# A change to a kernel

A Trainium2 kernel in Tile for eight cores. Each change is traced through the code before it is run; then its result is given, and at the end why.

## The inputs

From the reference program:

~~~python
kernel_name = 'mk_flamingo_gated_d2_seqx_r4_7fe27d'
~~~

The reference program's inputs, by name, type and shape, before any split over the cores:

~~~text
x: bfloat16 [32, 100, 256]
ctx_1024: bfloat16 [32, 361, 256]
g_xattn: bfloat16 [2]
g_ffn: bfloat16 [2]
L0_xattn_Q_weight: bfloat16 [256, 256]
L0_xattn_K_weight: bfloat16 [256, 256]
L0_xattn_V_weight: bfloat16 [256, 256]
L0_xattn_Q_A: bfloat16 [16, 256]
L0_xattn_Q_B: bfloat16 [256, 16]
L0_xattn_K_A: bfloat16 [16, 256]
L0_xattn_K_B: bfloat16 [256, 16]
L0_xattn_V_A: bfloat16 [16, 256]
L0_xattn_V_B: bfloat16 [256, 16]
L0_xattn_O_weight: bfloat16 [256, 256]
L0_ffn_gate_w: bfloat16 [8, 256]
L0_ffn_gate_b: bfloat16 [8]
L0_ffn_w1: bfloat16 [8, 1024, 256]
L0_ffn_b1: bfloat16 [8, 1024]
L0_ffn_w2: bfloat16 [8, 256, 1024]
L0_ffn_b2: bfloat16 [8, 256]
L1_ffn_w1: bfloat16 [1024, 256]
L1_ffn_b1: bfloat16 [1024]
L1_ffn_w2: bfloat16 [256, 1024]
L1_ffn_b2: bfloat16 [256]
L1_ffn_gamma: bfloat16 [256]
L1_ffn_beta: bfloat16 [256]
~~~

## The kernel

This version passes the check below.

~~~python
from contextlib import ExitStack
from concourse import mybir
import concourse.bass as bass
ET = mybir.EngineType
ALU = mybir.AluOpType
AF = mybir.ActivationFunctionType
AX = mybir.AxisListType
BF = mybir.dt.bfloat16
F16 = mybir.dt.float16
F32 = mybir.dt.float32
I32 = mybir.dt.int32
U32 = mybir.dt.uint32
CORES = ("core_a", "core_b", "hbm")
GROUPS = [list(range(8))]
T = 100
NB = 4
NT = T * NB
D = 256
H = 1024
NE = 8
KS = [(0, 128), (128, 128), (256, 105)]
SK = 361
EPS = 1e-5
RND = 1536.0
def input_shard_spec():
    return {
        "x": (CORES, None, None),
        "ctx_1024": (CORES, None, None),
        "L0_ffn_w1": (CORES, None, None),
        "L0_ffn_w2": (CORES, None, None),
        "L1_ffn_w1": (CORES, None),
        "L1_ffn_w2": (None, CORES),
    }
def kernel(tc, ins, outs):
    nc = tc.nc
    V, S, G, PE = nc.vector, nc.scalar, nc.gpsimd, nc.tensor
    with tc.sbuf_pool(name="sb", bufs=1) as sb, tc.sbuf_pool(name="wk", bufs=4) as wk:
        early = ExitStack()
        late = ExitStack()
        ps1 = ExitStack()
        ea = early.enter_context(tc.sbuf_pool(name="ea", bufs=1))
        pT = ps1.enter_context(tc.psum_pool(name="pT", bufs=3))
        pM = ps1.enter_context(tc.psum_pool(name="pM", bufs=3))
        pA = ps1.enter_context(tc.psum_pool(name="pA", bufs=1))
        def tpsum(dt):
            n = 512 if dt == F32 else 1024
            return pT.tile([128, n], dt, name="tp", tag="tp")
        def mpsum():
            return pM.tile([128, 512], F32, name="mm", tag="mm")
        small = pA.tile([128, 512], F32, name="small", tag="small")
        spare = pA.tile([128, 512], F32, name="spare", tag="spare")
        def apsum():
            return spare
        order = ExitStack()
        order.enter_context(tc.manual_schedule(engines={ET.PE, ET.Pool, ET.DVE, ET.Activation}))
        onesb = sb.tile([128, 128], BF, name="onesb")
        V.memset(onesb[:], 1.0)
        idb = sb.tile([128, 128], BF, name="idb")
        G.affine_select(out=idb[:], in_=onesb[:], compare_op=ALU.is_equal, fill=0.0, base=0, pattern=[[1, 128]], channel_multiplier=-1)
        cen = sb.tile([128, 2, D + 1], BF, name="cen")
        V.memset(cen[:, :, 0:D], -1.0 / D)
        V.memset(cen[:, :, D:D + 1], 1.0 / D)
        for k in range(2):
            G.affine_select(out=cen[:, k, k * 128:(k + 1) * 128], in_=cen[:, k, k * 128:(k + 1) * 128], compare_op=ALU.not_equal, fill=1.0 - 1.0 / D, base=0, pattern=[[1, 128]], channel_multiplier=-1)
        negh = sb.tile([128, 4], F32, name="negh")
        V.memset(negh[:], -0.5)
        onesf = sb.tile([128, 128], F32, name="onesf")
        V.memset(onesf[:], 1.0)
        cs = sb.tile([128, 33], F32, name="cs")
        V.memset(cs[:, 0:1], -200.0)
        xs = sb.tile([128, 2, 2 * NT], BF, name="xs")
        yTs = [sb.tile([128, 2, NT], BF, name=f"yT{i}") for i in range(3)]
        b1r = sb.tile([128, H], BF, name="b1r")
        hmT = [sb.tile([128, T], BF, name=f"hmT{i}") for i in range(3)]
        ld = nc.sync.dma_start
        xb = sb.tile([T, NB, D], BF, name="xb")
        w1n = ea.tile([128, 8, D], BF, name="w1n")
        w2n = ea.tile([128, 2, H], BF, name="w2n")
        w1s = ea.tile([128, D], BF, name="w1s")
        w2s = ea.tile([128, 2, 128], BF, name="w2s")
        cb = sb.tile([128, NB, 3, D], BF, name="cb")
        gts = sb.tile([128, 4], BF, name="gts")
        gw = sb.tile([8, D], BF, name="gw")
        gb = sb.tile([128, 8], BF, name="gb")
        b1n = sb.tile([8, H], BF, name="b1n")
        b2n = sb.tile([8, D], BF, name="b2n")
        gaB = sb.tile([128, D], BF, name="gaB")
        beB = sb.tile([128, D], BF, name="beB")
        b2B = sb.tile([128, D], BF, name="b2B")
        wqkvo, lA, lB, lBT = {}, {}, {}, {}
        for n in "QKV":
            lA[n] = ea.tile([128, D], BF, name="lA" + n)
            lBT[n] = ea.tile([128, D], BF, name="lBT" + n)
            V.memset(lA[n][:], 0.0)
            V.memset(lBT[n][:], 0.0)
        for n in "QKV":
            lB[n] = ea.tile([128, 2, 16], BF, name="lB" + n)
        def load_w(n):
            wqkvo[n] = ea.tile([128, 2, D], BF, name="w" + n)
            ld(out=wqkvo[n][:], in_=ins[f"L0_xattn_{n}_weight"].rearrange("(k p) e -> p k e", p=128))
        def load_lw(n):
            ld(out=lB[n][:], in_=ins[f"L0_xattn_{n}_B"].rearrange("(k p) r -> p k r", p=128))
            load_w(n)
            ld(out=lA[n][0:16, :], in_=ins[f"L0_xattn_{n}_A"][:, :])
        load_lw("Q")
        ld(out=xb[:], in_=ins["x"].rearrange("b t d -> t b d"))
        load_lw("K")
        ld(out=w1n[:], in_=ins["L0_ffn_w1"][0].rearrange("(a p) d -> p a d", p=128))
        ld(out=gts[:, 0:2], in_=ins["g_xattn"][:].partition_broadcast(128))
        ld(out=gts[:, 2:4], in_=ins["g_ffn"][:].partition_broadcast(128))
        load_lw("V")
        load_w("O")
        ld(out=w1s[:], in_=ins["L1_ffn_w1"][:, :])
        ld(out=w2s[:], in_=ins["L1_ffn_w2"].rearrange("(k p) h -> p k h", p=128))
        ld(out=gw[:], in_=ins["L0_ffn_gate_w"][:, :])
        ld(out=gb[:], in_=ins["L0_ffn_gate_b"][:].partition_broadcast(128))
        ld(out=w2n[:], in_=ins["L0_ffn_w2"][0].rearrange("(a p) d -> p a d", p=128))
        for t_, n in ((b1n, "L0_ffn_b1"), (b2n, "L0_ffn_b2")):
            ld(out=t_[:], in_=ins[n][:, :])
        V.memset(xs[:, :, NT:2 * NT], 0.0)
        V.memset(b1r[:], 0.0)
        for t_ in hmT:
            V.memset(t_[:], 0.0)
        ld(out=b1r[0:2, :], in_=ins["L1_ffn_b1"][:].partition_broadcast(2))
        for t_, n in ((gaB, "L1_ffn_gamma"), (beB, "L1_ffn_beta"), (b2B, "L1_ffn_b2")):
            ld(out=t_[:], in_=ins[n][:].partition_broadcast(128))
        G.memset(yTs[0][:], 0.0)
        for b in range(2):
            G.dma_start(out=cb[:, b, 0:2], in_=ins["ctx_1024"][b, 0:256].rearrange("(k p) e -> p k e", p=128))
        G.dma_start(out=cb[0:105, :, 2], in_=ins["ctx_1024"][:, 256:361].rearrange("b p e -> p b e"))
        for b in range(2, NB):
            G.dma_start(out=cb[:, b, 0:2], in_=ins["ctx_1024"][b, 0:256].rearrange("(k p) e -> p k e", p=128))
        def warm(n, pool=None):
            ps = (pool or apsum)()
            for _ in range(n):
                PE.matmul(ps[:, 0:128], onesb[:], onesb[:], start=True, stop=True)
        warm(24)
        wsend = ea.tile([128, 4, 1024], BF, name="wsend")
        wall = [sb.tile([128, 8, 1024], BF, name=f"wall{i}") for i in range(4)]
        asend = sb.tile([128, 2], F32, name="asend")
        aall = sb.tile([128, 8, 2], F32, name="aall")
        lsend = ea.tile([128, 512], BF, name="lsend")
        lw = sb.tile([128, 8, 512], BF, name="lw")
        mine = sb.tile([T, NB, D], BF, name="mine")
        coll = ExitStack()
        cc = coll.enter_context(tc.collective(replica_groups=GROUPS, shared_outs=[w[:] for w in wall] + [aall[:], lw[:]], sems=6))
        def send(dst, src, i):
            return cc.remote_dma_broadcast_einops(dst, src, remote_sem=cc.sems[i], repeat="R p f -> S p R f")
        xT = ea.tile([128, 2, NT], BF, name="xT")
        st = sb.tile([T, NB, 6], F32, name="bnst")
        mv0 = sb.tile([T, NB, 2], F32, name="mv0")
        r0 = sb.tile([T, NB], F32, name="r0")
        incs = [None] * 4
        def x_t(k):
            ps = tpsum(BF)
            for b in range(NB):
                PE.transpose(ps[:, b * T:(b + 1) * T], xb[:, b, k * 128:(k + 1) * 128], idb[0:T, 0:T])
            S.copy(xT[:, k], ps[:, 0:NT])
        def w1_part(half, cp):
            ps = tpsum(BF)
            for k in range(2):
                for i in range(4):
                    PE.transpose(ps[:, (k * 4 + i) * 128:(k * 4 + i + 1) * 128], w1n[:, half * 4 + i, k * 128:(k + 1) * 128], idb[:])
            cp(wsend[:, half], ps[:])
        def w2_part(dt_, cp):
            ps = tpsum(BF)
            for ht in range(8):
                PE.transpose(ps[:, ht * 128:(ht + 1) * 128], w2n[:, dt_, ht * 128:(ht + 1) * 128], idb[:])
            cp(wsend[:, 2 + dt_], ps[:])
        def send_w(i):
            incs[i] = send(wall[i][:], wsend[:, i], i)
        wc, lm = {}, {}
        def lora_t(n):
            ps = tpsum(BF)
            for k in range(2):
                PE.transpose(ps[0:16, k * 128:(k + 1) * 128], lB[n][:, k], idb[:])
            S.copy(lBT[n][0:16, :], ps[0:16, 0:256])
        def lora_m(n, add=True):
            lm[n] = mpsum()
            for k in range(2):
                if add:
                    PE.matmul(lm[n][:, k * 256:(k + 1) * 256], idb[:], wqkvo[n][:, k], start=True, stop=False)
                PE.matmul(lm[n][:, k * 256:(k + 1) * 256], lBT[n][:, k * 128:(k + 1) * 128], lA[n][:, :], start=not add, stop=True)
            wc[n] = ea.tile([128, 2, D], BF, name="wc" + n)
        rsB = ea.tile([128, 2, 128], BF, name="rsB")
        def lora_q():
            m = lm["Q"]
            rs = wk.tile([128, 2], F32, name="rs")
            for k in range(2):
                V.scalar_tensor_tensor(out=wc["Q"][:, k], in0=m[:, k * 256:(k + 1) * 256], scalar=1.0, in1=wqkvo["Q"][:, k], op0=ALU.mult, op1=ALU.add, accum_out=rs[:, k:k + 1])
            for k in range(2):
                V.tensor_scalar(rsB[:, k], onesb[:], rs[:, k:k + 1], -1.0 / D, ALU.mult, ALU.mult)
        def lora_kv(n):
            S.copy(wc[n][:].rearrange("p k e -> p (k e)"), lm[n][:])
        def prod(dst, l, r, extra=None):
            m = mpsum()
            for e in range(2):
                for f in range(2):
                    PE.matmul(m[:, e * 256:(e + 1) * 256], l[:, f, e * 128:(e + 1) * 128], r[:, f], start=(f == 0), stop=(f == 1 and extra is None))
                for f in range(2 if extra is not None else 0):
                    PE.matmul(m[:, e * 256:(e + 1) * 256], extra[:, f], r[:, f], start=False, stop=(f == 1))
            return lambda: S.copy(dst[:].rearrange("p k e -> p (k e)"), m[:])
        cT = [ea.tile([128, 2, SK], BF, name=f"cT{b}") for b in range(NB)]
        def ctx_t(b, cp):
            ps = tpsum(BF)
            for e in range(2):
                for kt, (k0, kn) in enumerate(KS):
                    PE.transpose(ps[:, e * 512 + k0:e * 512 + k0 + kn], cb[0:kn, b, kt, e * 128:(e + 1) * 128], idb[0:kn, 0:kn])
            cp(cT[b][:], ps[:].rearrange("p (e k) -> p e k", e=2)[:, :, 0:SK])
        Mw = ea.tile([128, 2, D], BF, name="Mw")
        qm = ea.tile([128, 2, NT], BF, name="qm")
        r16 = sb.tile([T, NB], F32, name="r16")
        r16n = sb.tile([T, NB], F32, name="r16n")
        tg = sb.tile([128, 4], F32, name="tg")
        ss = sb.tile([T, NB], F32, name="ss")
        at = [ea.tile([T, SK], BF, name=f"at{b}") for b in range(NB)]
        sm = {}
        def qm_k(k, cp):
            m = mpsum()
            for e in range(2):
                PE.matmul(m[:, 0:NT], Mw[:, e, k * 128:(k + 1) * 128], xT[:, e], start=(e == 0), stop=(e == 1))
            cp(qm[:, k], m[:, 0:NT])
        def score_mm(b):
            m = sm[b] = mpsum()
            for e in range(2):
                PE.matmul(m[0:T, 0:SK], qm[:, e, b * T:(b + 1) * T], cT[b][:, e], start=(e == 0), stop=(e == 1))
        def score_sm(b):
            m = sm[b]
            mx = wk.tile([T, 1], F32, name="mx")
            V.tensor_reduce(mx[:], m[0:T, 0:SK], AX.X, ALU.max)
            V.tensor_tensor(mx[:], mx[:], r16n[:, b:b + 1], ALU.mult)
            S.activation(at[b][:], m[0:T, 0:SK], AF.Exp, bias=mx[:], scale=r16[:, b:b + 1], accum_out=ss[:, b:b + 1])
        def score(b):
            score_mm(b)
            score_sm(b)
        def norm(b):
            sc = wk.tile([T, 1], F32, name="sc")
            V.reciprocal(sc[:], ss[:, b:b + 1])
            V.tensor_scalar(at[b][:], at[b][:], sc[:], tg[0:T, 0:1], ALU.mult, ALU.mult)
        def split(src, shape, name):
            hl = ea.tile([shape[0], 2] + shape[1:], BF, name=name)
            V.tensor_copy(hl[:, 0], src)
            V.tensor_tensor(hl[:, 1], src, hl[:, 0], ALU.subtract)
            return hl
        def gproj(l, r, name):
            m = mpsum()
            for f in range(2):
                for i in range(2):
                    for d in range(2):
                        PE.matmul(m[:, f * 8:(f + 1) * 8], l[:, d, f * 128:(f + 1) * 128], r[:, i, d], start=(i == 0 and d == 0), stop=(i == 1 and d == 1))
            return split(m[:, 0:16].rearrange("p (f e) -> p f e", f=2), [128, 2, 8], name)
        lora_t("Q")
        warm(5)
        lora_m("Q", add=False)
        lora_t("K")
        warm(3)
        lora_m("K")
        lora_q()
        lora_kv("K")
        x_t(0)
        x_t(1)
        warm(4)
        for b in range(NB):
            V.bn_stats(st[:, b], xb[:, b])
        prod(Mw, wc["Q"], wc["K"], rsB)()
        for b in range(NB):
            V.bn_aggr(mv0[:, b], st[:, b])
        G.tensor_scalar(r16[:], mv0[:, :, 1], float(D), D * EPS, ALU.mult, ALU.add)
        G.tensor_tensor(r16[:], r16[:], negh[0:T, :], ALU.pow)
        ctx_t(0, V.tensor_copy)
        ctx_t(1, V.tensor_copy)
        V.tensor_reduce(asend[:, 0:1], w1s[:], AX.X, ALU.add, apply_absolute_value=True)
        ctx_t(2, S.copy)
        S.activation(tg[:], gts[:], AF.Tanh)
        qm_k(0, S.copy)
        qm_k(1, V.tensor_copy)
        V.tensor_reduce(asend[:, 1:2], w2s[:].rearrange("p a b -> p (a b)"), AX.X, ALU.add, apply_absolute_value=True)
        ctx_t(3, S.copy)
        w1_part(0, V.tensor_copy)
        V.tensor_scalar(r16n[:], r16[:], -1.0, None, ALU.mult)
        lora_t("V")
        ps = tpsum(BF)
        for k in range(2):
            for f in range(2):
                PE.transpose(ps[:, (k * 2 + f) * 128:(k * 2 + f + 1) * 128], wqkvo["O"][:, f, k * 128:(k + 1) * 128], idb[:])
        woT = ea.tile([128, 2, D], BF, name="woT")
        S.copy(woT[:].rearrange("p k e -> p (k e)"), ps[:, 0:512])
        gwc = ea.tile([8, D], F32, name="gwc")
        gws = sb.tile([8, 1], F32, name="gws")
        gwh = ea.tile([8, 2, D], BF, name="gwh")
        gT = ea.tile([128, 2, 2, 8], BF, name="gT")
        score(0)
        score(1)
        V.tensor_reduce(gws[:], gw[:], AX.X, ALU.add)
        score(2)
        score_mm(3)
        lora_m("V")
        lora_kv("V")
        norm(0)
        score_sm(3)
        idh = sb.tile([128, 128], F16, name="idh")
        G.tensor_copy(idh[:], idb[:])
        triu = sb.tile([128, 128], BF, name="triu")
        G.affine_select(out=triu[:], in_=onesb[:], compare_op=ALU.is_gt, fill=0.0, base=0, pattern=[[1, 128]], channel_multiplier=-1)
        iot8 = sb.tile([128, 8], F32, name="iot8")
        G.iota(iot8[:], [[1, 8]], base=0, channel_multiplier=0, allow_small_or_imprecise_dtypes=True)
        iotp = sb.tile([128, NT], BF, name="iotp")
        G.iota(iotp[:], [[1, NT]], base=-200, channel_multiplier=0, allow_small_or_imprecise_dtypes=True)
        hold = sb.tile([1, 8], F32, name="hold")
        G.tensor_scalar(hold[:], gb[0:1, :], 1.0, None, ALU.mult)
        inc_a = send(aall[:], asend[:], 4)
        send_w(0)
        G.tensor_scalar(gws[:], gws[:], -1.0 / D, None, ALU.mult)
        G.tensor_scalar(gwc[:], gw[:], gws[:], 16.0, ALU.add, ALU.mult)
        G.tensor_copy(gwh[:, 0], gwc[:])
        G.tensor_tensor(gwh[:, 1], gwc[:], gwh[:, 0], ALU.subtract)
        x1 = sb.tile([T, NB, D], BF, name="x1")
        xc = sb.tile([T, NB, D + 1], BF, name="xc")
        s1 = sb.tile([T, NB], F32, name="s1")
        q1 = sb.tile([T, NB], F32, name="q1")
        nm1 = sb.tile([T, NB], F32, name="nm1")
        aT, ac, aps, acm = {}, {}, {}, {}
        def attn_t(b):
            ps = aps[b] = tpsum(BF)
            for kt, (k0, kn) in enumerate(KS):
                PE.transpose(ps[0:kn, kt * T:(kt + 1) * T], at[b][:, k0:k0 + kn], idb[0:T, 0:T])
        def attn_a(b):
            ps = aps[b]
            aT[b] = wk.tile([128, 3, T], BF, name="aT")
            V.tensor_copy(aT[b][:, 0:2].rearrange("p a b -> p (a b)"), ps[:, 0:2 * T])
            V.tensor_copy(aT[b][0:105, 2], ps[0:105, 2 * T:3 * T])
        def attn_b(b):
            m = acm[b] = mpsum()
            for e in range(2):
                for kt, (k0, kn) in enumerate(KS):
                    PE.matmul(m[:, e * T:(e + 1) * T], cb[0:kn, b, kt, e * 128:(e + 1) * 128], aT[b][0:kn, kt], start=(kt == 0), stop=(kt == 2))
        def attn_e(b):
            ac[b] = wk.tile([128, 2, T], BF, name="ac_")
            S.copy(ac[b][:].rearrange("p a b -> p (a b)"), acm[b][:, 0:2 * T])
        def att_l(b):
            n = 0
            for l, r in ((xT[:, :, b * T:(b + 1) * T], gT), (ac[b][:], ng)):
                for e in range(2):
                    PE.matmul(small[0:T, b * 16:(b + 1) * 16].rearrange("p (i e) -> p i e", i=2), l[:, e], r[:, :, e], start=(n == 0), stop=(n == 3))
                    n += 1
        Nw = ea.tile([128, 2, D], BF, name="Nw")
        def attn_c(b):
            m = mpsum()
            for e in range(2):
                PE.matmul(m[0:T, 0:D], ac[b][:, e], Nw[:, e], start=(e == 0), stop=(e == 1))
            V.scalar_tensor_tensor(out=x1[:, b], in0=m[0:T, 0:D], scalar=1.0, in1=xb[:, b], op0=ALU.mult, op1=ALU.add, accum_out=s1[:, b:b + 1])
            V.tensor_scalar(nm1[:, b:b + 1], s1[:, b:b + 1], -1.0 / D, None, ALU.mult)
        def attn_q(b):
            jk = wk.tile([T, D], BF, name="jk", bufs=2)
            S.activation(jk[:], x1[:, b], AF.Square, bias=nm1[:, b:b + 1], accum_out=q1[:, b:b + 1])
        mab = sb.tile([128, 2], F32, name="mab")
        sw = sb.tile([128, 2], F32, name="sw")
        qk = sb.tile([128, 2], F32, name="qk")
        asum = sb.tile([128, 2], F32, name="asum")
        qw = ea.tile([128, 2, D], BF, name="qw")
        def l1_a():
            cc.wait_inc(cc.sems[4], inc_a, acquire=[aall[:]])
            V.tensor_reduce(asum[:], aall[:].rearrange("p r c -> p c r"), AX.X, ALU.add)
            PE.matmul(small[:, 64:66], onesf[:], asum[:], start=True, stop=True)
        def l1_b1():
            V.tensor_scalar(mab[:], small[:, 64:66], 1.0 / (H * D), EPS, ALU.mult, ALU.max)
            V.reciprocal(sw[:], mab[:])
            V.tensor_scalar(qk[:], mab[:], tg[:, 3:4], None, ALU.mult)
        def l1_b2():
            V.tensor_scalar(qw[:, 0], w1s[:], sw[:, 0:1], 192.0, ALU.mult, ALU.add)
            V.tensor_scalar(qw[:, 1], w2s[:].rearrange("p a b -> p (a b)"), sw[:, 1:2], 192.0, ALU.mult, ALU.add)
            V.tensor_scalar(qw[:], qw[:], 191.0, 193.0, ALU.max, ALU.min)
        def l1_c():
            ps = pY.tile([128, 1024], BF, name="my", tag="my")
            for i in range(4):
                PE.transpose(ps[:, i * 128:(i + 1) * 128], qw[:, i // 2, (i % 2) * 128:(i % 2 + 1) * 128], idb[:])
            V.tensor_scalar(lsend[:], ps[:, 0:512], 192.0, None, ALU.subtract)
        psw = tpsum(BF)
        for k in range(2):
            for i in range(4):
                PE.transpose(psw[:, (k * 4 + i) * 128:(k * 4 + i + 1) * 128], w1n[:, 4 + i, k * 128:(k + 1) * 128], idb[:])
        attn_t(0)
        nw_e = prod(Nw, wc["V"], woT)
        attn_a(0)
        norm(1)
        attn_b(0)
        S.copy(wsend[:, 1, 0:512], psw[:, 0:512])
        norm(2)
        V.tensor_copy(wsend[:, 1, 512:1024], psw[:, 512:1024])
        send_w(1)
        nw_e()
        attn_e(0)
        attn_t(1)
        attn_a(1)
        norm(3)
        attn_c(0)
        attn_b(1)
        attn_t(2)
        attn_e(1)
        attn_a(2)
        attn_q(0)
        attn_c(1)
        attn_b(2)
        attn_e(2)
        attn_t(3)
        attn_a(3)
        ps = tpsum(BF)
        for i in range(2):
            for k in range(2):
                PE.transpose(ps[:, (i * 2 + k) * 8:(i * 2 + k + 1) * 8], gwh[:, i, k * 128:(k + 1) * 128], idb[0:8, 0:8])
        V.tensor_copy(gT[:].rearrange("p i k e -> p (i k e)"), ps[:, 0:32])
        attn_q(1)
        attn_c(2)
        attn_b(3)
        attn_e(3)
        uT = gproj(wqkvo["O"], gT, "uT")
        attn_q(2)
        attn_c(3)
        attn_q(3)
        ng = gproj(wc["V"], uT, "ng")
        l1_a()
        w2_part(0, V.tensor_copy)
        send_w(2)
        for b in range(NB):
            att_l(b)
        l1_b1()
        r1 = sb.tile([T, NB], F32, name="r1")
        lg = sb.tile([T, NB, 8], F32, name="lg")
        lg4 = small[0:T, 0:64].rearrange("p (b i e) -> p b i e", b=NB, i=2)
        m8 = sb.tile([T, NB, 8], F32, name="m8")
        i8 = sb.tile([T, NB, 8], U32, name="i8")
        tg1 = sb.tile([128, 1], F32, name="tg1")
        Gm = sb.tile([128, NB, 2, D], BF, name="Gm")
        def gate_a(lo, hi):
            G.tensor_scalar(r1[:, lo:hi], q1[:, lo:hi], D * EPS, None, ALU.add)
            G.tensor_tensor(r1[:, lo:hi], r1[:, lo:hi], negh[0:T, lo:hi], ALU.pow)
            V.tensor_copy(lg[:, lo:hi], lg4[:, lo:hi, 1])
            V.tensor_tensor(lg[:, lo:hi], lg[:, lo:hi], lg4[:, lo:hi, 0], ALU.add)
        def gate_b(lo, hi):
            V.tensor_tensor(lg[:, lo:hi], lg[:, lo:hi], r1[:, lo:hi].unsqueeze(2).to_broadcast([T, hi - lo, 8]), ALU.mult)
            V.tensor_tensor(lg[:, lo:hi], lg[:, lo:hi], gb[0:T].unsqueeze(1).to_broadcast([T, hi - lo, 8]), ALU.add)
            for b in range(lo, hi):
                V.max(out=m8[:, b], in_=lg[:, b])
            for b in range(lo, hi):
                V.max_index(out=i8[:, b], in_max=m8[:, b], in_values=lg[:, b])
        gm = {}
        def gmat(b):
            m = gm[b] = mpsum()
            for d in range(2):
                for kt, (k0, kn) in enumerate(KS):
                    PE.matmul(m[:, d * 256:(d + 1) * 256], cb[0:kn, b, kt, d * 128:(d + 1) * 128], cb[0:kn, b, kt], start=(kt == 0), stop=(kt == 2))
        def gmat_e(b):
            S.activation(Gm[:, b].rearrange("p a b -> p (a b)"), gm[b][:], AF.Copy, scale=tg1[:])
        V.tensor_scalar(tg1[:], tg[:, 1:2], 16.0 / T, None, ALU.mult)
        G.tensor_scalar(xc[:, :, D], nm1[:], -1.0, None, ALU.mult)
        gate_a(0, 3)
        gate_a(3, 4)
        gate_b(0, 3)
        def xc_(b):
            S.activation(xc[:, b, 0:D], x1[:, b], AF.Identity, bias=nm1[:, b:b + 1])
        gmat(0)
        gmat_e(0)
        xc_(0)
        gmat(1)
        gmat_e(1)
        xc_(1)
        psw = tpsum(BF)
        for ht in range(8):
            PE.transpose(psw[:, ht * 128:(ht + 1) * 128], w2n[:, 1, ht * 128:(ht + 1) * 128], idb[:])
        gmat(2)
        b1T = sb.tile([128, 10, 8], F32, name="b1T")
        psb = tpsum(BF)
        for h in range(10):
            src = b1n[:, h * 128:(h + 1) * 128] if h < 8 else b2n[:, (h - 8) * 128:(h - 7) * 128]
            PE.transpose(psb[:, h * 8:(h + 1) * 8], src, idb[0:8, 0:8])
        gate_b(3, 4)
        ex = sb.tile([T, NB, 8], F32, name="ex")
        i2 = sb.tile([T, NB, 2], F32, name="i2")
        es = sb.tile([T, NB], F32, name="es")
        w_ = sb.tile([T, NB], F32, name="w_")
        p1 = sb.tile([T, NB], F32, name="p1")
        oh = sb.tile([T, NE, NB], BF, name="oh")
        t1 = sb.tile([T, NE, NB], F32, name="t1")
        reg = sb.tile([1, 16], I32, name="reg")
        nn = sb.tile([1, 8], F32, name="nn")
        pos = sb.tile([T, NB], F32, name="pos")
        V.tensor_tensor(ex[:], m8[:], m8[:, :, 0:1].to_broadcast([T, NB, 8]), ALU.subtract)
        V.tensor_copy(i2[:], i8[:, :, 0:2])
        V.scalar_tensor_tensor(out=es[:], in0=ex[:, :, 1], scalar=-87.3, in1=i2[:, :, 1], op0=ALU.is_gt, op1=ALU.mult)
        V.tensor_tensor(es[:], es[:], i2[:, :, 0], ALU.max)
        V.tensor_tensor(oh[:], es[:].unsqueeze(1).to_broadcast([T, NE, NB]), iot8[0:T].unsqueeze(2).to_broadcast([T, NE, NB]), ALU.is_equal)
        S.activation(ex[:], ex[:], AF.Exp)
        pc = small[:, 128:192]
        PE.matmul(pc[:, 0:32], onesb[0:T, :], oh[:].rearrange("p e b -> p (e b)"), start=True, stop=True)
        PE.matmul(pc[0:T, 32:64], triu[0:T, 0:T], oh[:].rearrange("p e b -> p (e b)"), start=True, stop=True)
        S.copy(wsend[:, 3], psw[:])
        send_w(3)
        gmat(3)
        xc_(2)
        xc_(3)
        S.copy(b1T[:].rearrange("p k e -> p (k e)"), psb[:, 0:80])
        gmat_e(2)
        gd = sb.tile([1, 2], F32, name="gd")
        S.activation(gd[:], onesf[0:1, 0:2], AF.Gelu)
        gmat_e(3)
        V.tensor_tensor(w_[:], es[:], i2[:, :, 0], ALU.is_equal)
        V.tensor_tensor_scan(cs[:, 1:33], onesf[:, 0:32], pc[:, 0:32], -200.0, ALU.mult, ALU.add)
        c4 = cs[0:1, 0:32].rearrange("p (e b) -> p e b", b=NB)[:, :, 0]
        c4n = cs[0:1, 1:33].rearrange("p (e b) -> p e b", b=NB)[:, :, 3]
        V.tensor_tensor(t1[:].rearrange("p e b -> p (e b)"), pc[0:T, 32:64], cs[0:T, 0:32], ALU.add)
        V.tensor_tensor(nn[:], c4n, c4, ALU.subtract)
        V.tensor_tensor(t1[:], t1[:], oh[:], ALU.mult)
        V.tensor_reduce(p1[:], ex[:], AX.X, ALU.add)
        V.tensor_scalar(reg[:, 0:8], nn[:], 1.0, None, ALU.max)
        V.reciprocal(p1[:], p1[:])
        V.tensor_tensor(w_[:], w_[:], ex[:, :, 1], ALU.max)
        V.tensor_reduce(pos[:], t1[:].rearrange("p e b -> p b e"), AX.X, ALU.add)
        V.scalar_tensor_tensor(out=p1[:], in0=p1[:], scalar=16.0, in1=r1[:], op0=ALU.mult, op1=ALU.mult)
        V.tensor_scalar(reg[:, 8:16], c4, 200.0, None, ALU.add)
        V.tensor_tensor(w_[:], w_[:], p1[:], ALU.mult)
        Pw = ea.tile([T, NB, NT], BF, name="Pw")
        Pm = sb.tile([T, NB, NT], BF, name="Pm")
        for b in range(NB):
            V.tensor_scalar(Pw[:, b], iotp[0:T], pos[:, b:b + 1], w_[:, b:b + 1], ALU.is_equal, ALU.mult)
        _, nreg = nc.values_load_multi_w_load_instructions(reg[0:1, 0:8], engines=(ET.PE, ET.Activation, ET.DVE), min_val=1, max_val=NT, skip_runtime_bounds_check_because="token counts of one core, clamped to at least 1")
        _, oreg = nc.values_load_multi_w_load_instructions(reg[0:1, 8:16], engines=(ET.DVE, ET.Pool), min_val=0, max_val=NT, skip_runtime_bounds_check_because="a prefix sum of token counts of one core")
        shr = {}
        def shapes(e):
            for nm, eng in (("pe", PE), ("act", S), ("dve", V)):
                h = eng.shape_register(e)
                eng.move_shape([h], [[(1, nreg[e])]])
                shr[nm, e] = h
        m = [mpsum(), mpsum()]
        for b in range(NB):
            for k in range(2):
                PE.matmul(m[k][:, 0:NT], xc[:, b, k * 128:(k + 1) * 128], Pw[:, b], start=(b == 0), stop=(b == 3))
        V.tensor_copy(xs[:, 0, 0:NT], m[0][:, 0:NT])
        S.copy(xs[:, 1, 0:NT], m[1][:, 0:NT])
        shapes(0)
        shapes(1)
        for i in range(4):
            cc.wait_inc(cc.sems[i], incs[i], acquire=[wall[i][:]])
        ps1.close()
        ps2 = ExitStack()
        pH = ps2.enter_context(tc.psum_pool(name="pH", bufs=5))
        pY = ps2.enter_context(tc.psum_pool(name="pY", bufs=2))
        pW = ps2.enter_context(tc.psum_pool(name="pW", bufs=1))
        for t_ in yTs[1:]:
            G.memset(t_[:], 0.0)
        for b in range(2):
            G.tensor_scalar(Pm[:, b], iotp[0:T], pos[:, b:b + 1], None, ALU.is_equal)
        b2t = sb.tile([T, D], F32, name="b2t")
        PT = sb.tile([T, NB, NT], BF, name="PT")
        yc = sb.tile([128, 2, 2 * NT], BF, name="yc")
        xe, hT, my = {}, {}, {}
        def dispatch(e):
            if not e:
                xe[e] = xs
                return
            xe[e] = wk.tile([128, 2, NT], BF, name="xe", tag="xe")
            V.tensor_copy(xe[e][:], xs[:, :, bass.ds(oreg[e], NT)])
        wm = pW.tile([128, 512], F32, name="wm", tag="wm")
        def wpsum():
            return wm
        def up_down(e, downs, aside={}):
            pieces = [(d, half, i) for d in downs for half in range(2) for i in range(4)]
            if e < NE:
                hT[e] = wk.tile([128, 8, NT], BF, name="hT", tag="hT", bufs=3)
            for ht in range(8):
                half, i = divmod(ht, 4)
                if e < NE:
                    m = pH.tile([128, 512], F32, name="mh", tag="mh")
                    for k in range(2):
                        PE.matmul(m[:, 0:NT].shape_from_register(shr["pe", e]), wall[half][:, e, (k * 4 + i) * 128:(k * 4 + i + 1) * 128],
                                  xe[e][:, k, 0:NT].shape_from_register(shr["pe", e]), start=(k == 0), stop=(k == 1))
                    if ht in (1, 4, 6):
                        V.tensor_scalar(hT[e][:, ht].shape_from_register(shr["dve", e]), m[:, 0:NT].shape_from_register(shr["dve", e]), b1T[:, ht, e:e + 1], 0.0, ALU.add, ALU.max)
                    else:
                        S.activation(hT[e][:, ht].shape_from_register(shr["act", e]), m[:, 0:NT].shape_from_register(shr["act", e]), AF.Relu, bias=b1T[:, ht, e:e + 1])
                if ht in aside:
                    aside[ht]()
                if e < 4:
                    warm(2 if e < 2 else 1, wpsum)
                for d, half, i in pieces[ht * len(pieces) // 8:(ht + 1) * len(pieces) // 8]:
                    yT = yTs[d % 3]
                    if not i:
                        my[d] = pY.tile([128, 512], F32, name="my", tag="my")
                    for h_ in (2 * i, 2 * i + 1):
                        PE.matmul(my[d][:, 0:NT].shape_from_register(shr["pe", d]), wall[2 + half][:, d, h_ * 128:(h_ + 1) * 128],
                                  hT[d][:, h_].shape_from_register(shr["pe", d]), start=(h_ == 0), stop=(h_ == 7))
                    if i < 3:
                        continue
                    if half:
                        V.tensor_scalar(yT[:, 1].shape_from_register(shr["dve", d]), my[d][:, 0:NT].shape_from_register(shr["dve", d]), b1T[:, 9, d:d + 1], None, ALU.add)
                    else:
                        S.activation(yT[:, 0].shape_from_register(shr["act", d]), my[d][:, 0:NT].shape_from_register(shr["act", d]), AF.Identity, bias=b1T[:, 8, d:d + 1])
                    if d == NE - 2 and half:
                        V.tensor_copy(yc[:, :, bass.ds(oreg[d], NT)], yT[:])
                    elif d == NE - 1:
                        V.tensor_copy(yc[:, half, bass.ds(oreg[d], NT)], yT[:, half])
                    elif half and d < NE - 2:
                        G.tensor_copy(yc[:, :, bass.ds(oreg[d], NT)], yT[:])
        def perm_t(p):
            ps = pH.tile([128, 1024], BF, name="mh", tag="mh")
            for b in range(NB):
                PE.transpose(ps[0:T, b * T:(b + 1) * T], Pm[:, b, p * T:(p + 1) * T], idb[0:T, 0:T])
            V.tensor_copy(PT[:, p], ps[0:T, 0:NT])
        dispatch(0)
        dispatch(1)
        def pm(b):
            V.tensor_scalar(Pm[:, b], iotp[0:T], pos[:, b:b + 1], None, ALU.is_equal)
        for e in range(NE):
            aside = {}
            if e + 2 < NE:
                aside[2] = lambda e=e: dispatch(e + 2)
            if e == 2:
                aside[4] = lambda: pm(2)
                aside[6] = lambda: pm(3)
            elif 3 <= e < 3 + NB:
                aside[5] = lambda e=e: perm_t(e - 3)
            up_down(e, [[], [], [0], [1, 2]][e] if e < 4 else [e - 1], aside)
            if e < 2:
                (l1_c if e else l1_b2)()
                inc_l = send(lw[:], lsend[:], 5) if e else None
            if e + 2 < NE:
                shapes(e + 2)
        up_down(NE, [NE - 1])
        warm(12, wpsum)
        G.tensor_scalar(gaB[:], gaB[:], -16.0 / D, None, ALU.mult)
        G.tensor_scalar(b2t[:], b2B[0:T], tg[0:T, 3:4], None, ALU.mult)
        cc.wait_inc(cc.sems[5], inc_l, acquire=[lw[:]])
        coll.close()
        ps2.close()
        early.close()
        la = late.enter_context(tc.sbuf_pool(name="la", bufs=1, reuse_waits="tile"))
        every = [la.tile([T, 8, D], BF, name=f"every{b}") for b in range(NB)]
        cc = coll.enter_context(tc.collective(replica_groups=GROUPS, shared_outs=[e[:] for e in every], sems=4))
        pT = late.enter_context(tc.psum_pool(name="pT3", bufs=3))
        pM = late.enter_context(tc.psum_pool(name="pM3", bufs=2))
        pU = late.enter_context(tc.psum_pool(name="pU3", bufs=2))
        pW = late.enter_context(tc.psum_pool(name="pW3", bufs=1))
        wm = pW.tile([128, 512], F32, name="wm3", tag="wm3")
        ysb = la.tile([T, NB, D + 1], BF, name="ysb")
        for p in range(NB):
            ps = mpsum() if p == 3 else tpsum(F32)
            for k in range(2):
                PE.matmul(ps[0:T, 0:D + 1], yc[:, k, p * T:(p + 1) * T], cen[:, k], start=(k == 0), stop=(k == 1))
            if p % 2:
                V.tensor_scalar(ysb[:, p], ps[0:T, 0:D + 1], tg[0:T, 2:3], None, ALU.mult)
            else:
                S.activation(ysb[:, p], ps[0:T, 0:D + 1], AF.Copy, scale=tg[0:T, 2:3])
        warm(4, wpsum)
        x2 = la.tile([T, NB, D], BF, name="x2")
        x3 = la.tile([T, NB, D], F32, name="x3")
        x3b = la.tile([T, NB, D], F32, name="x3b")
        stt = {n: sb.tile([T, NB], F32, name=n) for n in ("m2", "q2_", "r2", "s3", "q3", "r3")}
        def col(n, b):
            return stt[n][:, b:b + 1]
        def rstd(r, q, b, scale=1.0):
            G.tensor_scalar(col(r, b), col(q, b), scale, D * EPS, ALU.mult, ALU.add)
            G.tensor_tensor(col(r, b), col(r, b), negh[0:T, 0:1], ALU.pow)
        def chain(b):
            t = {}
            def x2_mm():
                t["x2m"] = mpsum()
                PE.matmul(t["x2m"][0:T, 0:D + 1], idb[0:T, 0:T], xc[:, b], start=True, stop=False)
                for p in range(NB):
                    PE.matmul(t["x2m"][0:T, 0:D + 1], PT[:, p, b * T:(b + 1) * T], ysb[:, p], start=False, stop=(p == 3))
            def x2_ev():
                S.copy(x2[:, b], t["x2m"][0:T, 0:D])
            def x2_m():
                V.tensor_copy(col("m2", b), t["x2m"][0:T, D:D + 1])
            def x2_tr():
                t["p"] = tpsum(BF)
                for k in range(2):
                    PE.transpose(t["p"][:, k * T:(k + 1) * T], x2[:, b, k * 128:(k + 1) * 128], idb[0:T, 0:T])
            def x2_sq():
                jk = wk.tile([T, D], BF, name="jk", bufs=2)
                S.activation(jk[:], x2[:, b], AF.Square, accum_out=col("q2_", b))
            def x2_cp():
                t["x2T"] = la.tile([128, 2, T], BF, name="x2T", bufs=3)
                S.copy(t["x2T"][:].rearrange("p k t -> p (k t)"), t["p"][:, 0:2 * T])
            def x2_rs():
                rstd("r2", "q2_", b)
            def x3_mm():
                t["m"] = mpsum()
                for k in range(2):
                    PE.matmul(t["m"][0:T, 0:D], t["x2T"][:, k], Gm[:, b, k], start=(k == 0), stop=(k == 1))
            def x3_res():
                V.scalar_tensor_tensor(out=x3[:, b], in0=t["m"][0:T, 0:D], scalar=col("r2", b), in1=x2[:, b], op0=ALU.mult, op1=ALU.add, accum_out=col("s3", b))
            def x3_sq():
                jk = wk.tile([T, D], BF, name="jk", bufs=2)
                S.activation(jk[:], x3[:, b], AF.Square, bias=col("s3", b), scale=-float(D), accum_out=col("q3", b))
            def x3_c():
                t["h"] = la.tile([T, D], F32, name="h", bufs=3)
                S.activation(t["h"][:], x3[:, b], AF.Identity, bias=col("s3", b), scale=-float(D))
            def x3_h():
                G.tensor_tensor(t["h"][:], t["h"][:], gaB[0:T], ALU.mult)
            def x3_rs():
                rstd("r3", "q3", b, D ** -2.0)
            def ln1():
                t["am"] = wk.tile([T, 4], F32, name="am")
                V.scalar_tensor_tensor(out=t["h"][:], in0=t["h"][:], scalar=col("r3", b), in1=beB[0:T], op0=ALU.mult, op1=ALU.add)
            def ln2():
                V.tensor_reduce(t["am"][:, 0:1], t["h"][:], AX.X, ALU.max, apply_absolute_value=True)
            def ln3():
                am = t["am"]
                V.tensor_scalar(am[:, 0:1], am[:, 0:1], EPS, 1.0 / 127, ALU.max, ALU.mult)
                V.reciprocal(am[:, 1:2], am[:, 0:1])
            def ln4():
                t["q"] = la.tile([T, D], F16, name="q", bufs=3)
                V.tensor_scalar(t["q"][:], t["h"][:], t["am"][:, 1:2], RND, ALU.mult, ALU.add)
            def hm():
                am = t["am"]
                t["hm"] = wk.tile([T, 2], BF, name="hm")
                G.tensor_tensor(am[:, 3:4], am[:, 1:2], sw[0:T, 0:1], ALU.mult)
                G.tensor_scalar(t["hm"][:, 0:1], am[:, 3:4], 1.0, None, ALU.mult)
                G.tensor_tensor(t["hm"][:, 1:2], am[:, 3:4], t["hm"][:, 0:1], ALU.subtract)
                G.tensor_tensor(am[:, 2:3], am[:, 0:1], mab[0:T, 0:1], ALU.mult)
            def q_tr():
                t["p"] = tpsum(F16)
                for k in range(2):
                    PE.transpose(t["p"][:, k * T:(k + 1) * T], t["q"][:, k * 128:(k + 1) * 128], idh[0:T, 0:T])
            def hm_tr():
                t["p2"] = tpsum(BF)
                PE.transpose(t["p2"][0:2, 0:T], t["hm"][:], idb[0:T, 0:T])
            def q_cp():
                t["qT"] = la.tile([128, 2, T], BF, name="qT", bufs=3)
                V.tensor_scalar(t["qT"][:].rearrange("p a b -> p (a b)"), t["p"][:, 0:2 * T], RND, None, ALU.subtract)
            def hm_cp():
                S.copy(hmT[b % 3][0:2, :], t["p2"][0:2, 0:T])
            def up0():
                t["m"] = [pU.tile([128, 512], F32, name="up", tag="up") for _ in range(2)]
                for hf, m in enumerate(t["m"]):
                    for k in range(2):
                        PE.matmul(m[0:T, :], t["qT"][:, k], lw[:, hf * 4:(hf + 1) * 4, k * 128:(k + 1) * 128], start=(k == 0), stop=False)
            def up1():
                for hf, m in enumerate(t["m"]):
                    PE.matmul(m[0:T, :], hmT[b % 3][:], b1r[:, hf * 512:(hf + 1) * 512], start=False, stop=True)
                t["g"] = la.tile([T, H], BF, name="g", bufs=3)
            def gelu(hf):
                def f():
                    S.activation(t["g"][:, hf * 512:(hf + 1) * 512], t["m"][hf][0:T, :], AF.Gelu, scale=t["am"][:, 2:3])
                return f
            parts = 2
            w = H // parts
            def g_max(i):
                def f():
                    if not i:
                        t["bm"] = wk.tile([T, 4], F32, name="bm")
                    V.tensor_reduce(t["bm"][:, i:i + 1], t["g"][:, i * w:(i + 1) * w], AX.X, ALU.max, apply_absolute_value=True)
                return f
            def x3_m():
                S.activation(x3b[:, b], x3[:, b], AF.Identity, bias=col("m2", b))
            def x3_a():
                G.tensor_tensor(x3b[:, b], x3b[:, b], b2t[:], ALU.add)
            def x3_b():
                V.scalar_tensor_tensor(out=x3b[:, b], in0=x3[:, b], scalar=col("m2", b), in1=b2t[:], op0=ALU.add, op1=ALU.add)
            def g_sc():
                bm = t["bm"]
                V.tensor_tensor(bm[:, 0:1], bm[:, 0:1], bm[:, 1:2], ALU.max)
                V.tensor_scalar(bm[:, 0:1], bm[:, 0:1], EPS, 1.0 / 127, ALU.max, ALU.mult)
                V.reciprocal(bm[:, 2:3], bm[:, 0:1])
                t["q2"] = la.tile([T, H], F16, name="q2", bufs=3)
                t["g2T"] = la.tile([128, 8, T], BF, name="g2T", bufs=3)
            def bq():
                bm = t["bm"]
                G.tensor_tensor(bm[:, 3:4], bm[:, 0:1], qk[0:T, 1:2], ALU.mult)
            def g_q(i):
                def f():
                    V.tensor_scalar(t["q2"][:, i * w:(i + 1) * w], t["g"][:, i * w:(i + 1) * w], t["bm"][:, 2:3], RND, ALU.mult, ALU.add)
                return f
            def hs(i):
                return range(i * 8 // parts, (i + 1) * 8 // parts)
            def g_tr(i):
                def f():
                    t["p", i] = tpsum(F16)
                    for j, h_ in enumerate(hs(i)):
                        PE.transpose(t["p", i][:, j * T:(j + 1) * T], t["q2"][:, h_ * 128:(h_ + 1) * 128], idh[0:T, 0:T])
                return f
            def g_cp(i):
                def f():
                    S.activation(t["g2T"][:, hs(i)[0]:hs(i)[-1] + 1].rearrange("p a b -> p (a b)"), t["p", i][:, 0:len(hs(i)) * T], AF.Copy, bias=-RND)
                return f
            def down(i):
                def f():
                    if not i:
                        t["m"] = mpsum()
                    for h_ in hs(i):
                        PE.matmul(t["m"][0:T, 0:D], t["g2T"][:, h_], lw[:, h_, 256:512], start=(h_ == 0), stop=(h_ == 7))
                return f
            def out():
                V.scalar_tensor_tensor(out=mine[:, b], in0=t["m"][0:T, 0:D], scalar=t["bm"][:, 3:4], in1=x3b[:, b], op0=ALU.mult, op1=ALU.add)
            def give():
                inc = send(every[b][:], mine[:, b], b)
                cc.wait_inc(cc.sems[b], inc, acquire=[every[b][:]])
                ld(out=outs[0].rearrange("(r b) t d -> b t r d", b=NB)[b], in_=every[b][:])
            return {
                "x2_mm": x2_mm, "x2_m": x2_m, "x2_ev": x2_ev, "x2_tr": x2_tr, "x2_sq": x2_sq, "x2_rs": x2_rs, "x2_cp": x2_cp,
                "x3_mm": x3_mm, "x3_res": x3_res, "x3_c": x3_c, "x3_sq": x3_sq, "x3_h": x3_h, "x3_rs": x3_rs, "ln1": ln1, "ln2": ln2,
                "ln3": ln3, "hm": hm, "ln4": ln4, "q_tr": q_tr, "hm_tr": hm_tr, "q_cp": q_cp, "up0": up0, "hm_cp": hm_cp, "x3_m": x3_m,
                "up1": up1, "gelu0": gelu(0), "gelu1": gelu(1), "max0": g_max(0), "max1": g_max(1), "g_sc": g_sc, "q0": g_q(0),
                "bq": bq, "tr0": g_tr(0), "q1": g_q(1), "tr1": g_tr(1), "cp0": g_cp(0), "x3_a": x3_a, "cp1": g_cp(1), "down0": down(0),
                "down1": down(1), "out": out, "give": give,
            }
        steps = [chain(b) for b in range(NB)]
        for name in """
            x2_mm.0 x2_m.0 x2_mm.1 x2_ev.0 x2_tr.0 x2_sq.0 x2_rs.0 x2_ev.1 x2_cp.0 x2_mm.2 x2_sq.1 x2_tr.1 x2_m.1 x2_m.2 x2_ev.2 x2_rs.1
            x2_sq.2 x3_mm.0 w.3 x2_tr.2 x3_res.0 x2_rs.2 x2_cp.1 x2_cp.2 x3_c.0 w.4 x3_mm.1 x3_sq.0 x3_h.0 x3_mm.2 x3_res.1 x3_sq.1 x3_res.2
            w.5 x2_mm.3 x3_rs.0 ln1.0 ln2.0 x3_c.1 ln3.0 x2_ev.3 x3_rs.1 x2_sq.3 x2_m.3 w.6 x2_tr.3 x3_h.1 hm.0 x2_cp.3 w.6 x3_mm.3 ln4.0
            x3_sq.2 w.1 q_tr.0 ln1.1 w.2 hm_tr.0 q_cp.0 x3_rs.2 x3_c.2 ln2.1 up0.0 hm_cp.0 x3_h.2 x3_m.2 ln3.1 up1.0 ln4.1 gelu0.0 q_tr.1
            ln1.2 x2_rs.3 ln2.2 gelu1.0 x3_res.3 hm.1 q_cp.1 w.9 hm_tr.1 x3_c.3 x3_h.3 x3_sq.3 hm_cp.1 w.1 up0.1 max0.0 x3_rs.3 ln3.2 up1.1
            max1.0 x3_m.0 ln4.2 q_tr.2 g_sc.0 gelu0.1 hm.2 gelu1.1 ln1.3 q0.0 q_cp.2 ln2.3 w.8 hm_tr.2 max0.1 ln3.3 bq.0 tr0.0 hm_cp.2 up0.2
            x3_m.1 q1.0 hm.3 up1.2 tr1.0 ln4.3 q_tr.3 cp0.0 gelu0.2 max1.1 x3_a.0 g_sc.1 hm_tr.3 q_cp.3 cp1.0 down0.0 down1.0 max0.2 gelu1.2
            q0.1 max1.2 up0.3 hm_cp.3 out.0 g_sc.2 up1.3 q1.1 give.0 tr0.1 gelu0.3 bq.1 q0.2 max0.3 w.3 tr1.1 bq.2 tr0.2 cp0.1 gelu1.3 x3_a.1
            q1.2 max1.3 down0.1 cp0.2 cp1.1 x3_m.3 tr1.2 x3_a.3 g_sc.3 down0.2 cp1.2 q0.3 down1.1 w.1 tr0.3 q1.3 tr1.3 down1.2 cp0.3 out.1
            down0.3 bq.3 cp1.3 x3_a.2 out.2 down1.3 out.3 give.1 give.3 give.2
        """.split():
            n, b = name.split(".")
            if n == "w":
                warm(int(b), wpsum)
            else:
                steps[int(b)][n]()
        coll.close()
        order.close()
        late.close()
~~~

## The check

Each version is built for the chip and then run in the instruction-level simulator with its race detector on. The run must end, and the outputs must be finite and agree with the reference within bounds. A version can fail by a data race, a semaphore race, a deadlock, NaN or inf, wrong values, a read of memory that it has not written, or a refusal by the build. The simulator fills memory that was never written with NaN and refuses most reads of bytes that still belong to an earlier tile. Tile gives a tile its slot at its first write; tiles of one tag take their slots in the order in which the code first writes them, while other ready work may be reordered; a deadlock over slots is found when the kernel is built.

## Change 1, to the kernel above

~~~diff
--- before.py
+++ after.py
@@ -393,37 +393,41 @@
         attn_t(1)
         attn_a(1)
         norm(3)
+        warm(3)
         attn_c(0)
         attn_b(1)
         attn_t(2)
         attn_e(1)
         attn_a(2)
         attn_q(0)
-        attn_c(1)
-        attn_b(2)
-        attn_e(2)
-        attn_t(3)
-        attn_a(3)
         ps = tpsum(BF)
         for i in range(2):
             for k in range(2):
                 PE.transpose(ps[:, (i * 2 + k) * 8:(i * 2 + k + 1) * 8], gwh[:, i, k * 128:(k + 1) * 128], idb[0:8, 0:8])
         V.tensor_copy(gT[:].rearrange("p i k e -> p (i k e)"), ps[:, 0:32])
+        warm(4)
+        attn_c(1)
+        attn_b(2)
+        attn_e(2)
+        attn_t(3)
+        uT = gproj(wqkvo["O"], gT, "uT")
+        attn_a(3)
         attn_q(1)
+        warm(4)
         attn_c(2)
         attn_b(3)
         attn_e(3)
-        uT = gproj(wqkvo["O"], gT, "uT")
+        ng = gproj(wc["V"], uT, "ng")
         attn_q(2)
+        warm(4)
+        for b in range(NB - 1):
+            att_l(b)
         attn_c(3)
+        att_l(3)
         attn_q(3)
-        ng = gproj(wc["V"], uT, "ng")
-        l1_a()
         w2_part(0, V.tensor_copy)
         send_w(2)
-        for b in range(NB):
-            att_l(b)
-        l1_b1()
+        l1_a()
         r1 = sb.tile([T, NB], F32, name="r1")
         lg = sb.tile([T, NB, 8], F32, name="lg")
         lg4 = small[0:T, 0:64].rearrange("p (b i e) -> p b i e", b=NB, i=2)
@@ -620,6 +624,8 @@
                 aside[5] = lambda e=e: perm_t(e - 3)
             up_down(e, [[], [], [0], [1, 2]][e] if e < 4 else [e - 1], aside)
             if e < 2:
+                if not e:
+                    l1_b1()
                 (l1_c if e else l1_b2)()
                 inc_l = send(lw[:], lsend[:], 5) if e else None
             if e + 2 < NE:
~~~

### Trace

1. The diff in order.
 - `warm(3)` and three `warm(4)` are added. They write `spare` (pA) on PE.
 - The gT transposes move ahead of `attn_c(1)`. They use one "tp" tile, `gwh` and `gT`.
 - `uT` moves between `attn_t(3)` and `attn_a(3)`, and `ng` moves before `attn_q(2)`. Each takes one "mm" tile.
 - `att_l(0..2)` moves before `attn_c(3)`, and `att_l(3)` after it. They write `small` columns 0:64.
 - `l1_a()` moves behind `send_w(2)`. It uses sems[4], `asum` and `small[:, 64:66]`.
 - `l1_b1()` moves into the expert loop, e == 0, after `up_down(0, ...)`. It reads `small[:, 64:66]`.

2. Added warms. `PE.matmul(ps[:, 0:128], onesb[:], onesb[:], start=True, stop=True)` targets `spare`, which lives in pA, still open here. Nobody reads `spare`, and the writes share the PE queue. The operands are bf16 and were written at the top. Nothing is disturbed.

3. Does the gT block find its sources? `gwh` is written on Pool after `send_w(0)`, ahead of this place, and it needs only `gw` and `gws`. The "tp" ring has 3 slots: `attn_t(1)` and `attn_t(2)` were evacuated by `attn_a(1)` and `attn_a(2)`, and the gT tile is copied by the next V line. `attn_t(3)` is then read by `attn_a(3)`, behind `uT`'s V split, which needs only PE work already queued. No cycle appears.

4. "mm" ring, 3 slots, in the new order: m of `attn_c(1)`, `acm[2]`, `uT`, m of `attn_c(2)`, `acm[3]`, `ng`, m of `attn_c(3)`. Each is read by V or S before the slot comes round: `uT` by its split, `acm[3]` by `attn_e(3)`, `ng` by its split. `uT` reads `gT`, written earlier. `ng` reads `uT` and `wc["V"]`, both written. This ring closes.

5. `att_l(0..2)` needs `ac[0..2]` and `ng`. `attn_e(2)` precedes it, and "ac_" has 4 buffers. `att_l(3)` needs `ac[3]`, made by `attn_e(3)`, also earlier.

6. Do the start flags in `small` damage sums? For b=0, n runs 0..3 with start only at n=0, and the four groups run one after another. The Trainium skill's PSUM page says a first_mm clears bits over the bank, not data. `l1_a` now starts after all four groups finish, and `pc` later writes columns 128:192. Columns 64:66 keep their data while the bank belongs to `small`.

7. `l1_a` still has `wait_inc(cc.sems[4], inc_a, ...)` before the reduce of `aall`, with the send far earlier. The w sends use sems 0..3. Moving the wait behind `send_w(2)` adds no missing increment.

8. Now `l1_b1`. `V.tensor_scalar(mab[:], small[:, 64:66], ...)` formerly ran before `gate_a`. Between its old and new places stand `ps1.close()` and the opening of pH (5), pY (2) and pW (1). ps1 held pT 3 + pM 3 + pA 2 = 8 banks, and the new pools total 8. Every bank of ps1, that of `small` included, is handed on.

9. Is `small` still owned when read? A tile's release depends on all of its accessors, so the late V read becomes one that the successor of its bank must wait for. In `up_down(0)`, ht=0 writes a "mh" tile, ht=1 the second, and ht=4 the fifth; `warm(2, wpsum)` writes `wm` at ht=0. V handles ht=1, 4, 6, and `l1_b1` follows all of them on V in the manual order.

10. If a first write of pH or `wm` waits for `small`, PE cannot pass it. V's tensor_scalar at ht=1 then waits for PE, and the V read that would free `small` stands behind that tensor_scalar: a cycle. That applies if waits cover the closed pools together, as the explicit `reuse_waits="tile"` on the later pool `la` hints the default does.

11. Could tile-wise waits save it? With banks laid out in order, pT 0–2, pM 3–5 and pA 6–7, `small` would be bank 6, falling in pY, whose first write is in `l1_c` at e=1, after `l1_b1`. That layout would survive; `small` in bank 7 would meet `wm` instead. The lines do not show the layout. If release happened at close regardless of later accessors, the read would meet a tile whose pool has gone.

12. Other consumers: `mab`, `sw` and `qk` are sb tiles, first read in `l1_b2` and later. That order holds.

13. Weighing: the reordering before `ps1.close()` holds up. The read of `small` after its pool closed is the fault expected. The likeliest form is a slot cycle between PE's first writes into the new pools and V's late read, found at the build; a stale-tile refusal is second.

Verdict before the run: it deadlocks (chance of passing: 14 in 100).

### Result

The version deadlocked.

~~~text
concourse.bass_interp.DeadlockException: Deadlock detected!
Core 0, ins I-863, BassTilePoolBoundary (release boundary of pool pA) from kernel.py::547 deadlocked waiting for instruction I-936, InstTensorScalarPtr from kernel.py::366 to complete in instruction I-863
Core 0, ins I-863, BassTilePoolBoundary (release boundary of pool pA) from kernel.py::547 deadlocked waiting for instruction I-1987, BassTileRelease from test.py::541 to start in instruction I-863
Core 0, ins I-869, BassTilePoolBoundary (alloc boundary of pool pY) from kernel.py::550 deadlocked waiting for instruction I-863, BassTilePoolBoundary (release boundary of pool pA) from kernel.py::547 to complete in instruction I-869
Core 0, ins I-872, BassTilePoolBoundary (alloc boundary of pool pW) from kernel.py::551 deadlocked waiting for instruction I-863, BassTilePoolBoundary (release boundary of pool pA) from kernel.py::547 to complete in instruction I-872
Core 0, ins I-890, InstMatmult from kernel.py::136 deadlocked waiting for instruction I-872, BassTilePoolBoundary (alloc boundary of pool pW) from kernel.py::551 to complete in instruction I-890
Core 0, ins I-891, InstMatmult from kernel.py::136 deadlocked waiting for instruction I-872, BassTilePoolBoundary (alloc boundary of pool pW) from kernel.py::551 to complete in instruction I-891
Core 0, ins I-891, InstMatmult from kernel.py::136 deadlocked waiting for instruction I-890, InstMatmult from kernel.py::136 to start in instruction I-891
Core 0, ins I-893, InstMatmult from kernel.py::578 deadlocked waiting for instruction I-891, InstMatmult from kernel.py::136 to start in instruction I-893
Core 0, ins I-894, InstMatmult from kernel.py::578 deadlocked waiting for
~~~

## Trying a fix

Steps 10 and 13 found this slot cycle: pA's release boundary I-863 waits for I-936, the read of `small` in `l1_b1`. Boundaries I-869 (pY) and I-872 (pW) wait for I-863, and the warm matmul I-890 waits for I-872. The message is cut after I-894.

~~~diff
--- before.py
+++ after.py
@@ -545,4 +545,5 @@
         for i in range(4):
             cc.wait_inc(cc.sems[i], incs[i], acquire=[wall[i][:]])
+        l1_b1()
         ps1.close()
         ps2 = ExitStack()
@@ -625,6 +626,4 @@
             up_down(e, [[], [], [0], [1, 2]][e] if e < 4 else [e - 1], aside)
             if e < 2:
-                if not e:
-                    l1_b1()
                 (l1_c if e else l1_b2)()
                 inc_l = send(lw[:], lsend[:], 5) if e else None
~~~

The last access to `small` now precedes `ps1.close()`, so pA's boundary waits only for work ahead of the new pools. `l1_b1` stays late, after the `l1_a` matmul, and `l1_b2` still follows it. Tiles and slots are unchanged. The remaining risk is a fault in the earlier reordering that the deadlock hid, but the three-slot "mm" and "tp" rings recount without a cycle. Chance of passing: 91 in 100.

The patched version passed the check.

The run confirms that reading `small` ahead of `ps1.close()` cures the deadlock for the check, and that the reordering before the close hid no second fault; the patched version was not run on a chip. The patch gives up placing `l1_b1()` behind `up_down(0, ...)`, but keeps it later than in the starting kernel. The old place before `gate_a` would also precede the close, at the price of undoing that move.

## Why change 1 failed

The message shows the wait: pY and pW, opened in place of closed pools, wait for the release boundary of pA as a whole, and that boundary waits for the late read of `small`. The printed part ends before V's link, which follows from the code: the ht=1 `V.tensor_scalar` needs the ht=1 matmul, which stands on PE behind the warm matmuls into `wm`. V cannot pass that `V.tensor_scalar` under the manual order, so the read behind it never starts. In the starting kernel `l1_b1()` stood before `gate_a`, ahead of the close, and needed only PE work already queued.

On a chip. The build stops while the instructions are being ordered, so no program exists and nothing reaches a chip.

The trace in hindsight. The forecast was right, by the right cause. Steps 8 to 10 decided it.

Step 10's "if waits cover the closed pools together" rested on a guess from `reuse_waits="tile"`. The message settles it as far as pA: pY and pW wait for pA's release boundary as a whole, so step 11's escape by bank is closed, as is its doubt about release at close regardless of later accessors.

Step 12 is false in "first read in `l1_b2` and later" for `mab`: `V.reciprocal(sw[:], mab[:])` in `l1_b1` reads it first.

Step 13 was right that the reordering before `ps1.close()` holds up: the patched version keeps it and passed.

To carry over. When an access to a tile moves later under a manual engine order, check whether it crosses the close of the tile's pool, and whether an earlier instruction on the same engine needs, directly or through another engine's order, a write into a pool opened in its place.
